# A change to a kernel

A Trainium2 kernel in raw Bass. Each change is traced through the code before it is run; then its result is given, and at the end why.

## The inputs

From the reference program:

~~~python
kernel_name = 'mk_seq_preln_d1_jaxref_r4_332231'
_drawn_inputs = setup_inputs
def setup_inputs(seed: int=0):
    np.random.seed(seed)
    _w = jnp.asarray
    def _L0_attn_setup():
        import jax, jax.numpy as jnp
        import numpy as np
        B, S, QD = (2, 1024, 512)
        H, D = (32, 64)
        INNER = H * D
        key = jax.random.key(seed)
        ks = jax.random.split(key, 6)
        scale = 1.0 / np.sqrt(QD)
        return {'hidden_states': jax.random.normal(ks[0], (B, S, QD), dtype=jnp.float32), 'Wq': jax.random.normal(ks[1], (QD, INNER), dtype=jnp.float32) * scale, 'Wk': jax.random.normal(ks[2], (QD, INNER), dtype=jnp.float32) * scale, 'Wv': jax.random.normal(ks[3], (QD, INNER), dtype=jnp.float32) * scale, 'Wo': jax.random.normal(ks[4], (INNER, QD), dtype=jnp.float32) * (1.0 / np.sqrt(INNER)), 'bo': jax.random.normal(ks[5], (QD,), dtype=jnp.float32) * 0.01}
    _L0_attn_in = _L0_attn_setup()
    def _L0_ffn_setup():
        import jax, jax.numpy as jnp
        import numpy as np
        E, TOP_K, D, H = (8, 2, 512, 352)
        B, S = (2, 512)
        key = jax.random.key(seed)
        ks = jax.random.split(key, 8)
        x = jax.random.normal(ks[0], (B, S, D), dtype=jnp.float32)
        gate_w = jax.random.normal(ks[1], (E, D), dtype=jnp.float32) * (1.0 / np.sqrt(D))
        gate_b = jax.random.normal(ks[2], (E,), dtype=jnp.float32) * 0.01
        bias = jnp.zeros((E,), dtype=jnp.float32)
        w1 = jax.random.normal(ks[3], (E, H, D), dtype=jnp.float32) * (1.0 / np.sqrt(D))
        b1 = jax.random.normal(ks[4], (E, H), dtype=jnp.float32) * 0.01
        w2 = jax.random.normal(ks[5], (E, D, H), dtype=jnp.float32) * (1.0 / np.sqrt(H))
        b2 = jax.random.normal(ks[6], (E, D), dtype=jnp.float32) * 0.01
        return {'x': x, 'gate_w': gate_w, 'gate_b': gate_b, 'bias': bias, 'w1': w1, 'b1': b1, 'w2': w2, 'b2': b2}
    _L0_ffn_in = _L0_ffn_setup()
    _d = {'L0_attn_hidden_states': _L0_attn_in['hidden_states'], 'L0_attn_Wq': _L0_attn_in['Wq'], 'L0_attn_Wk': _L0_attn_in['Wk'], 'L0_attn_Wv': _L0_attn_in['Wv'], 'L0_attn_Wo': _L0_attn_in['Wo'], 'L0_attn_bo': _L0_attn_in['bo'], 'L0_ffn_gate_w': _L0_ffn_in['gate_w'], 'L0_ffn_gate_b': _L0_ffn_in['gate_b'], 'L0_ffn_bias': _L0_ffn_in['bias'], 'L0_ffn_w1': _L0_ffn_in['w1'], 'L0_ffn_b1': _L0_ffn_in['b1'], 'L0_ffn_w2': _L0_ffn_in['w2'], 'L0_ffn_b2': _L0_ffn_in['b2']}
    _x0 = _d['L0_attn_hidden_states']
    _d['L0_attn_hidden_states'] = jax.random.normal(jax.random.fold_in(jax.random.key(seed), 1), (1, 2048, 512), dtype=_x0.dtype)
    del _x0
    return _d
def setup_inputs(seed=0):
    import zlib
    import numpy as np
    out = dict(_drawn_inputs(seed))
    spreads = {'L0_ffn_bias': (0.0, 0.1)}
    factors = {'L0_ffn_b1': 8.0, 'L0_ffn_b2': 8.0}
    for name, (base, spread) in spreads.items():
        noise = np.random.default_rng([zlib.crc32(name.encode()), seed]).standard_normal(out[name].shape)
        drawn = base * np.exp(spread * noise) if base else spread * noise
        out[name] = jnp.asarray(drawn.astype(out[name].dtype))
    for name, factor in factors.items():
        out[name] = (out[name] * factor).astype(out[name].dtype)
    return out
~~~

## The kernel

This version passes the check below. Parts that the changes do not touch are left out, as marked.

~~~python
from contextlib import ExitStack
import concourse.bass as bass
from concourse import mybir
F32 = mybir.dt.float32
F32R = mybir.dt.float32r
BF16 = mybir.dt.bfloat16
F16 = mybir.dt.float16
I32 = mybir.dt.int32
U16 = mybir.dt.uint16
U32 = mybir.dt.uint32
ALU = mybir.AluOpType
ACT = mybir.ActivationFunctionType
AX_X = mybir.AxisListType.X
ds = bass.ds
P = 128
T = 2048
D = 512
INNER = 2048
HD = 64
NT = T // P
FB = D // P
CW = 512
NC = INNER // CW
# ... lines 24 to 26 left out
E = 8
H = 352
EH = E * H
HB = 3
HR = H - 2 * P
W1T = EH // P
NS = T * 2 // P + E - 1
# ... lines 34 to 46 stand in the diff
        assert at + (2 if dt in (BF16, F16, U16) else 4) * cols <= 229344 - BASE, name
        return nc.alloc_sbuf_tensor_at(name, [parts, cols], dt, offset=BASE + at)
# ... lines 49 to 84 left out
    x2 = sb("x2", D, 174 * KB)
# ... lines 86 to 92 stand in the diff
    ident = sb("ident", P, M0)
    ones = sb("ones", P, M0 + 512, F32R)
    neg_ident = sb("neg_ident", P, M0 + 512, F32R)
# ... lines 96 to 118 left out
    slot_token = sb("slot_token", TW, M0 + 7072, I32)
    slot_gate = sb("slot_gate", TW, M0 + 7232)
    tile_expert = sb("tile_expert", TW, M0 + 7392, I32)
    b1T = sb("b1T", HB * E, M0 + 7552)
    b2T = sb("b2T", FB * E, M0 + 7712)
    zero = sb("zero", D, 198 * KB)
    zero16 = sb("zero16", D, 198 * KB + 512, U16)
    w1_hi = sb("w1_hi", FB * EH, 0, F32R)
    w1_lo = sb("w1_lo", FB * EH, 44 * KB, F32R)
    w2_hi = sb("w2_hi", E * HB * D, 88 * KB, F32R)
    w2_lo = sb("w2_lo", E * HB * D, 136 * KB, F32R)
# ... lines 130 to 137 left out
    meta_in = sb("meta_in", 2 * P, M0 + 3072)
    R2 = 196 * KB
    used = [R2]
    def small_sb(name, cols, dt=F32):
        at_ = used[0]
# ... lines 143 to 152 left out
    before = small_sb("before", P, BF16)
# ... lines 154 to 160 left out
    slot_i = [small_sb(f"slot_i{b}", 2, I32) for b in range(2)]
    vals = [small_sb(f"vals{b}", 4) for b in range(2)]
# ... lines 163 to 165 left out
    meta_row = sb("meta_row", 1, M0 + 8000, I32)
# ... lines 167 to 173 left out
    add_after = sb("add_after", NS, M0 + 6656, I32)
# ... lines 175 to 189 stand in the diff
        def sem(name):
            return ctx.enter_context(nc.semaphore(name))
        pA = pb("pA", 4)
        pK = pb("pK", 2)
        pT = pb("pT", 1)
        pX = pb("pX", 1)
# ... lines 196 to 205 left out
        s_wq = [sem(f"s_wq{i}") for i in range(NC)]
# ... lines 207 to 230 left out
        wk_lo_ready = sem("wk_lo_ready")
# ... lines 232 to 265 left out
        xn2_ready = sem("xn2_ready")
        xp_ready = sem("xp_ready")
        s_xr = sem("s_xr")
        xr_zeroed = sem("xr_zeroed")
        zero_early = sem("zero_early")
        s_xr_last = sem("s_xr_last")
        dots_done = sem("dots_done")
# ... lines 273 to 276 left out
        dump_stored = sem("dump_stored")
# ... lines 278 to 287 left out
        w_put = sem("w_put")
        w_hi_ready = sem("w_hi_ready")
        w_lo_ready = sem("w_lo_ready")
        neg_ready = sem("neg_ready")
        w_sub_put = sem("w_sub_put")
        w_act_ready = sem("w_act_ready")
        meta_filled = sem("meta_filled")
        s_meta = [sem(f"s_meta{i}") for i in range(2)]
        s_metain = sem("s_metain")
# ... lines 297 to 305 left out
        experts_ready = sem("experts_ready")
        after_ready = sem("after_ready")
        meta_put = sem("meta_put")
        ids_ready = sem("ids_ready")
        far_ready = sem("far_ready")
# ... lines 311 to 317 stand in the diff
        gT_hi_ready = sem("gT_hi_ready")
        gT_lo_ready = sem("gT_lo_ready")
        h_put = sem("h_put")
        h_ready = sem("h_ready")
# ... lines 322 to 326 left out
        y_ready = sem("y_ready")
        w1_rows = w1.rearrange("e h d -> (e h) d")
        WSTEPS = W1T + E * HB
        w_bank = lambda k: (pK, pK, pA, pA, pA, pA)[k % 6][:, (0, 1, 0, 1, 2, 3)[k % 6] * 512:((0, 1, 0, 1, 2, 3)[k % 6] + 1) * 512]
        PE_STEPS = [*range(4), 11, 15, 19, 22, 25, 31, 37]
        W1_SUBS = sum(k < W1T for k in PE_STEPS)
        DVE_STEPS = [k for k in range(WSTEPS) if k not in PE_STEPS]
        def w_step(k, w1_to, w2_to, bank):
# ... lines 335 to 339 left out
            at_ = (e * HB + hb) * D
# ... lines 341 to 351 left out
        blocks = lambda a: a[:, :].rearrange("p (f n) -> p f n", f=FB)
# ... lines 353 to 362 stand in the diff
                sp.dma_start(wk_in[:, :].rearrange("p (f n) -> p f n", f=FB),
                             Wk[:, c * CW:(c + 1) * CW].rearrange("(f p) n -> p f n", p=P)).then_inc(s_wk, 16)
# ... lines 365 to 373 left out
                    sp.dma_start(gw_in[:, :], gate_w).then_inc(s_b, 16)
# ... lines 375 to 395 stand in the diff
            def load_pair(n, b):
                sp.dma_start(wv_in[:, b * D:(b + 1) * D].rearrange("p (f n) -> p f n", f=FB),
                             Wv[:, ds(n * P, P)].rearrange("(f p) n -> p f n", p=P)).then_inc(s_wv[b], 16)
                sp.dma_start(wo_in[:, b * D:(b + 1) * D], Wo[ds(n * P, P), :]).then_inc(s_wv[b], 16)
            load_pair(0, 0)
            load_pair(1, 1)
            sp.wait_ge(wk_lo_ready, NC * FB)
            load_wq(0)
            sp.wait_ge(xnT_ready, NT)
            for g in range(4):
# ... lines 406 to 417 stand in the diff
            def next_wq(c):
# ... lines 419 to 479 left out
            sp.wait_ge(q_put, NC * NT - 1)
            load_w1(14, 15, s_w1b)
            sp.wait_ge(q_put, NC * NT)
# ... lines 483 to 485 left out
            sp.wait_ge(dots_done, E * (NT - 2))
            load_w1(17, W1T, s_w1c)
            sp.wait_ge(o_put, NC * NT)
# ... lines 489 to 493 left out
            sp.wait_ge(w_sub_put, 4)
            load_w2(3)
# ... lines 496 to 517 stand in the diff
            sp.wait_ge(s_add[1], 16 * (NS // 2))
            sp.wait_ge(x2_stored, 16 * NT)
            sp.wait_ge(dump_stored, 16)
        @block.gpsimd
        def _(pool):
# ... lines 523 to 577 left out
            pool.wait_ge(dump_stored, 16)
            pool.affine_select(before[:, :], ones_b[:, :], pattern=[[1, P]], base=0, channel_multiplier=-1,
# ... lines 580 to 586 stand in the diff
            def step(r, i, ins):
# ... lines 588 to 590 left out
            def put_mask(r, b, stored):
# ... lines 592 to 597 left out
                if stored is not None:
                    pool.wait_ge(s_meta[b], stored)
                    pool.nop(nofuse=True)
                pool.tensor_copy(vals[b][:, :].rearrange("p (c v) -> p c v", v=2)[:, :, 0],
                                 idp[:, ds(r, 1)].to_broadcast([P, 2]))
# ... lines 603 to 614 stand in the diff
                pool.wait_ge(slot_ready, r + 1)
                step(r, 4, pool.tensor_tensor(pair2(prod), pair2(hot[b]), over2(slot8[b]), ALU.mult))
                step(r, 5, pool.tensor_tensor(pair2(prod)[:, :, 0:4], pair2(prod)[:, :, 0:4], pair2(prod)[:, :, 4:8], ALU.add))
# ... lines 618 to 655 stand in the diff
                    other = pool.value_load(add_after[0:1, i - 1:i], min_val=16, max_val=16 * NS)
                if i == NS - 1:
                    last = pool.value_load(add_last[0:1, 0:1], min_val=16, max_val=16 * NS)
# ... lines 659 to 662 left out
                if i >= 3:
                    pool.wait_ge(s_add[1 - i % 2], other)
                    pool.nop(nofuse=True)
# ... lines 666 to 672 stand in the diff
            def put_b2(e):
                pool.tensor_copy(w2_in[e][:, :].rearrange("p (f n) -> p f n", f=FB)[:, :, H:H + 1],
                                 b2T[:, e * FB:(e + 1) * FB].unsqueeze(2)).then_inc(b2_put, 1)
# ... lines 676 to 681 stand in the diff
            def tab(ins):
                tabled[0] += 1
                ins.then_inc(table_step, 1)
                pool.wait_ge(table_step, tabled[0])
# ... lines 686 to 690 left out
            pool.wait_ge(qs_ready, NC * NT)
            pool.wait_ge(o_put, NC * NT)
            pool.wait_ge(x2_stored, 16 * NT)
            pool.wait_ge(dots_done, E * (NT - 2))
# ... lines 695 to 699 left out
            tab(pool.tensor_scalar(spare, tiles_of, -1.0, float(EROWS), ALU.mult, ALU.add))
            row8 = small[:, 4 * E:5 * E].unsqueeze(1)
# ... lines 702 to 714 stand in the diff
            tab(pool.tensor_copy(padt[:, :].unsqueeze(2), by8(cmp[:, :])[:, :, 0:1]))
            pool.tensor_scalar(tile_expert[:, :], padt[:, :], float(E - 1), None, ALU.min).then_inc(experts_ready, 1)
            pool.wait_ge(w_put, W1T)
# ... lines 718 to 723 stand in the diff
            tab(pool.tensor_tensor(same[:, :], padt[:, 1:TW], padt[:, 0:NS], ALU.subtract))
            tab(pool.tensor_scalar(same[:, :], same[:, :], 0.0, None, ALU.is_equal))
            tab(pool.tensor_tensor(same2[:, 0:1], padt[:, NS - 1:NS], padt[:, NS - 3:NS - 2], ALU.subtract))
# ... lines 727 to 734 left out
            pool.tensor_copy(add_after[:, :], same[:, :]).then_inc(after_ready, 1)
            pool.wait_ge(after_ready, 1)
            pool.wait_ge(ids_ready, 1)
            for i in range(NS):
                add_out(i)
            pool.wait_ge(s_add[0], 16 * (NS // 2 + 1))
            pool.wait_ge(s_add[1], 16 * (NS // 2))
            pool.dma_reset()
        @block.scalar
        def _(act):
            def split_wk(c, b):
# ... lines 746 to 749 left out
                at_ = (c * FB + b) * CW
# ... lines 751 to 954 left out
            def put_xn2T(t):
# ... lines 956 to 961 stand in the diff
                act_qs(m, c % 2)
            act_unit(8, 0)
            act_qx(3, 1)
            act_unit(9, 1)
# ... lines 966 to 971 stand in the diff
            act_qx(4, 0)
# ... lines 973 to 982 left out
            act_qs(13, 1)
# ... lines 984 to 989 stand in the diff
                for c in range(NC):
# ... lines 991 to 994 left out
                    act_qsT(m - 1, (c - 1) % 2)
# ... lines 996 to 1007 stand in the diff
                nc.scalar.copy(dst, src).then_inc(w_hi_ready, 1)
            def w_act_lo(k):
                act.wait_ge(w_sub_put, PE_STEPS.index(k) + 1)
                src, rows, dst = w_step(k, w1_lo, w2_lo, w_bank(k))
                nc.scalar.copy(dst, src).then_inc(w_act_ready, 1)
            act.wait_ge(o_put, NC * NT)
# ... lines 1014 to 1020 left out
            w_hi(4)
            w_act_lo(2)
# ... lines 1023 to 1082 stand in the diff
                dve.wait_ge(sqrt_ready, n + 1)
                nc.vector.reciprocal(rs[:, 1:2], rs[:, 0:1]).then_inc(rstd_step, 1)
                dve.wait_ge(rstd_step, 4 * n + 1)
                nc.vector.tensor_scalar(rs[:, 2:3], mv[:, 1:2], EPS, rs[:, 1:2], ALU.add, ALU.mult).then_inc(rstd_step, 1)
                dve.wait_ge(rstd_step, 4 * n + 2)
                nc.vector.tensor_scalar(rs[:, 3:4], rs[:, 2:3], rs[:, 1:2], -0.5, ALU.mult, ALU.mult).then_inc(rstd_step, 1)
                dve.wait_ge(rstd_step, 4 * n + 3)
                nc.vector.tensor_scalar(rs[:, 4:5], rs[:, 3:4], 1.5, rs[:, 1:2], ALU.add, ALU.mult).then_inc(rstd_step, 1)
# ... lines 1091 to 1104 left out
            def lo(dst, src, hi):
                return nc.vector.tensor_tensor(dst, src, f(hi), ALU.subtract)
            def split_wk(c, b):
                dve.wait_ge(wk_hi_ready, c * FB + b + 1)
                at_ = (c * FB + b) * CW
# ... lines 1110 to 1234 left out
            def dve_qsT(m, b):
                dve.wait_ge(qsT_hi_ready, m + 1)
                s = slice(b * CW, (b + 1) * CW)
                lo(qsT_lo[:, s], pA[:, (2 + b) * 512:(3 + b) * 512], qsT_hi[:, s]).then_inc(qsT_lo_ready, 1)
            def dve_qx(t, b):
                dve.wait_ge(xnT_hi_ready, t + (NC * NT + 1))
                s = slice(b * D, (b + 1) * D)
                lo(xnT_lo[:, s], xnT_in[:, :], xnT_hi[:, s]).then_inc(xnT_lo_ready, 1)
# ... lines 1243 to 1249 left out
            def layernorm2(t):
                newton_rstd(NT + t)
                if not (isinstance(t, int) and t == 0):
                    dve.wait_ge(xp_ready, t)
                    dve.wait_ge(xn2T_put, 1)
                normalize(xn2[:, :], x2[:, :]).then_inc(xn2_ready, 1)
            def dots(t, first, last):
# ... lines 1257 to 1268 stand in the diff
                    dve.wait_ge(score_put, 1 if t == 0 else 2)
                    s, dots_of = scores_pe[:, :], pT[:, 0:E]
                else:
                    dve.wait_ge(dots_done, E * t)
# ... lines 1273 to 1284 left out
                nc.vector.tensor_copy(topi[:, ds(t * E, E)], topi8[:, :]).then_inc(top_kept, 1)
# ... lines 1286 to 1391 left out
            dots(NT - 2, 4, E)
# ... lines 1393 to 1405 stand in the diff
                c8 = by8(cmp[:, 0:E * E])
# ... lines 1407 to 1412 left out
                v.tensor_tensor(c8, by8(tri8[:, :]), many(tiles_of, E), ALU.mult).then_inc(tiles_step, 1)
# ... lines 1414 to 1416 left out
            lo_steps(0, 6)
            put_scores(NT - 1)
# ... lines 1419 to 1431 stand in the diff
            def put_gates():
# ... lines 1433 to 1447 stand in the diff
                    dve.wait_ge(y_put, i - 1)
                v.tensor_copy(hT_hi[b][:, :], hT).then_inc(hT_hi_ready, 1)
                dve.wait_ge(hT_hi_ready, i + 1)
                lo(hT_lo[b][:, :], hT, hT_hi[b][:, :]).then_inc(hT_lo_ready, 1)
            def dve_y(i, b, added):
# ... lines 1453 to 1490 stand in the diff
                nc.tensor.matmul(dst, lhs[0], rhs[0], start=start, stop=False)
                nc.tensor.matmul(dst, lhs[0], rhs[1], start=False, stop=False)
                return nc.tensor.matmul(dst, lhs[1], rhs[0], start=False, stop=stop)
            def two(pair, at, n):
                return (pair[0][:, at:at + n] if isinstance(at, int) else pair[0][:, ds(at, n)],
                        pair[1][:, at:at + n] if isinstance(at, int) else pair[1][:, ds(at, n)])
# ... lines 1497 to 1750 left out
            def subtract_hi(k):
                pe.wait_ge(w_hi_ready, k + 1)
                raw(k, False)
                dst, rows, hi = w_step(k, w1_hi, w2_hi, w_bank(k))
# ... lines 1755 to 1781 left out
            def meta_transpose():
                pe.wait_ge(s_metain, 16)
                m = meta_in[0:TW, :].rearrange("p (r v) -> p r v", v=2)
                nc.tensor.transpose(pX[:, 0:TW], m[:, :, 0], ident[0:TW, 0:TW])
                nc.tensor.transpose(pX[:, TW:2 * TW], m[:, :, 1], ident[0:TW, 0:TW]).then_inc(meta_put, 1)
            for k in range(16, WSTEPS - 2):
# ... lines 1788 to 1806 stand in the diff
                    last = nc.tensor.transpose(pX[0:w, n * P:(n + 1) * P], h_in[:, n * P:n * P + w], ident[:, :])
# ... lines 1808 to 1820 stand in the diff
                return pe.value_load(tile_expert[0:1, ds(i, 1)], min_val=0, max_val=E - 1)
# ... lines 1822 to 1842 stand in the diff
            pe_y(NS - 1, 0, expert(NS - 1))
# ... lines 1844 to 1861 left out
~~~

## The check

Each version is built for the chip and then run in the instruction-level simulator with its race detector on. The run must end, and the outputs must be finite and agree with the reference within bounds. A version can fail by a data race, a semaphore race, a deadlock, NaN or inf, wrong values, a read of memory that it has not written, or a refusal by the build. The simulator fills memory that was never written with NaN and refuses most reads of bytes that still belong to an earlier tile.

## Change 1, to the kernel above

~~~diff
--- before.py
+++ after.py
@@ -34,13 +34,15 @@
 TW = NS + 1
 EROWS = T // P + 1
 MROWS = E * EROWS + 1
+ZROWS = -(-MROWS // 10)
+ZEROED = 10 * ZROWS
 FAR = 1e30
 EPS = 1e-5
 KB = 1024
 BASE = 16512
 def block_kernel(nc, x, Wq, Wk, Wv, Wo, bo, gate_w, gate_b, gbias, w1, b1, w2, b2, out):
     xnT_dram = nc.dram_tensor("xnT_dram", (NT, P, D), F32, kind="Internal").ap()
-    xr_dram = nc.dram_tensor("xr_dram", (MROWS * P, 2 * D), U16, kind="Internal").ap()
+    xr_dram = nc.dram_tensor("xr_dram", (ZEROED * P, 2 * D), U16, kind="Internal").ap()
     meta_dram = nc.dram_tensor("meta_dram", (MROWS * P, 2), F32, kind="Internal").ap()
     meta_rows = meta_dram.rearrange("(r p) v -> r (p v)", p=P)
     def sb(name, cols, at, dt=F32, parts=P):
@@ -86,7 +88,7 @@
     xn2 = sb("xn2", D, 176 * KB)
     xp = sb("xp", 2 * D, 178 * KB, U16)
     xp_last = sb("xp_last", 2 * D, 180 * KB, U16)
-    gprod = sb("gprod", D, 201 * KB)
+    gprod = [sb("gprod0", D, 201 * KB), sb("gprod1", D, 198 * KB)]
     gw_b = sb("gw_b", 5 * D, 180 * KB)
     gw_late = sb("gw_late", 3 * D, 190 * KB)
     M0 = 200 * KB
@@ -175,15 +177,15 @@
     add_last = sb("add_last", 1, M0 + 6976, I32)
     far = sb("far", TW, M0 + 6816)
     gate_e = sb("gate_e", TW, M0 + 7840)
-    gT_hi = sb("gT_hi", D, 184 * KB, F32R)
-    gT_lo = sb("gT_lo", D, 186 * KB, F32R)
-    gx = sb("gx", D, 188 * KB)
-    h_in = sb("h_in", H, 190 * KB)
-    hT_hi = [sb("hT_hi0", HB * P, 190 * KB + 1408, F32R), sb("hT_hi1", HB * P, M0 + 5120, F32R)]
-    hT_lo = [sb("hT_lo0", HB * P, 190 * KB + 2944, F32R), sb("hT_lo1", HB * P, 190 * KB + 4480, F32R)]
-    xgT = [sb(f"xgT{b}", 2 * D, (196 + 2 * b) * KB, U16) for b in range(2)]
-    y_last = sb("y_last", D, 198 * KB)
-    y = sb("y", 2 * D, M0 + 1024)
+    gT_hi = [sb(f"gT_hi{b}", D, (184 + 4 * b) * KB, F32R) for b in range(2)]
+    gT_lo = [sb(f"gT_lo{b}", D, (186 + 4 * b) * KB, F32R) for b in range(2)]
+    gx = [sb(f"gx{b}", D, (186 + 4 * b) * KB) for b in range(2)]
+    h_in = sb("h_in", H, 192 * KB)
+    hT_hi = [sb("hT_hi0", HB * P, 192 * KB + 1408, F32R), sb("hT_hi1", HB * P, M0 + 5120, F32R)]
+    hT_lo = [sb("hT_lo0", HB * P, 192 * KB + 2944, F32R), sb("hT_lo1", HB * P, 192 * KB + 4480, F32R)]
+    xgT = sb("xgT", 2 * D, M0 + 1024, U16)
+    y = [sb("y0", D, 198 * KB), sb("y1", D, M0 + 3072)]
+    y_last = sb("y_last", D, 188 * KB)
     with ExitStack() as ctx:
         def pb(name, n=1):
             return ctx.enter_context(nc.psum_tensor(name, [P, n * 512], F32))
@@ -311,7 +313,8 @@
         tanh_ready = sem("tanh_ready")
         gates_ready = sem("gates_ready")
         hT_ones = sem("hT_ones")
-        s_xt = [sem(f"s_xt{i}") for i in range(2)]
+        s_xt = sem("s_xt")
+        rows_ready = sem("rows_ready")
         rec_lo = sem("rec_lo")
         rec_hi = sem("rec_hi")
         s_add = [sem(f"s_add{i}") for i in range(2)]
@@ -353,10 +356,11 @@
         gw_bank = (pA[:, 0:512], pA[:, 512:1024], gw_late[:, 2 * D:3 * D])
         m_bank = lambda n: pA[:, 0:512] if isinstance(n, int) and n >= NP - 4 else pX[:, :]
         halves = lambda a: a[:, :].rearrange("p (a n) -> p a n", a=2)
-        y_bank = lambda i: pA[:, (i - (NS - 2)) * 512:(i - (NS - 3)) * 512] if isinstance(i, int) and i >= NS - 2 else pK[:, 512:1024]
+        h_bank = (pK[:, 0:H], pA[:, 0:H])
+        y_bank = (pK[:, 512:1024], pA[:, 512:1024])
         hT = pT[:, 0:HB * P]
         planes = lambda a: a[:, :].rearrange("p (h n) -> p h n", h=2)
-        words = lambda a: a[:, :].bitcast(U16).rearrange("p (n h) -> p h n", h=2)
+        words = lambda a: a.bitcast(U16).rearrange("p (n h) -> p h n", h=2)
         @block.sync
         def _(sp):
             def load_wk(c):
@@ -375,21 +379,9 @@
             sp.dma_start(bo_b[:, :], bo.partition_broadcast(P)).then_inc(s_small, 16)
             sp.dma_start(gb_b[:, :], gate_b.partition_broadcast(P)).then_inc(s_small, 16)
             sp.dma_start(gb2_b[:, :], gbias.partition_broadcast(P)).then_inc(s_small, 16)
-            def zero_rows(first, last):
-                for e in range(first, last):
-                    sp.dma_start(xr_dram[e * EROWS * P:(e + 1) * EROWS * P, :].rearrange("(p r) (h n) -> p (r h) n", p=P, h=2),
-                                 zero16[:, :].unsqueeze(1).to_broadcast([P, 2 * EROWS, D])).then_inc(xr_zeroed, 16)
-            sp.wait_ge(wk_lo_ready, FB)
-            load_wk(1)
-            sp.wait_ge(zero_early, 1)
-            zero_rows(0, 3)
-            sp.wait_ge(wk_lo_ready, 2 * FB)
-            load_wk(2)
-            zero_rows(3, 6)
-            sp.dma_start(xr_dram[E * EROWS * P:MROWS * P, :].rearrange("p (h n) -> p h n", h=2),
-                         zero16[:, :].unsqueeze(1).to_broadcast([P, 2, D])).then_inc(xr_zeroed, 16)
-            sp.wait_ge(wk_lo_ready, 3 * FB)
-            load_wk(3)
+            for c in range(1, NC):
+                sp.wait_ge(wk_lo_ready, c * FB)
+                load_wk(c)
             def load_wq(c):
                 sp.dma_start(wk_in[:, :].rearrange("p (f n) -> p f n", f=FB),
                              Wq[:, c * CW:(c + 1) * CW].rearrange("(f p) n -> p f n", p=P)).then_inc(s_wq[c], 16)
@@ -406,12 +398,13 @@
                 sp.dma_start(xnT_dram[4 * g:4 * g + 4].rearrange("t p n -> p t n"),
                              xnT[:, 4 * g * D:4 * (g + 1) * D].rearrange("p (t n) -> p t n", t=4)
                              ).then_inc(xnT_stored, 16)
-            zero_rows(6, E)
-            sp.wait_ge(xr_zeroed, 16 * (E + 1))
+            sp.wait_ge(zero_early, 1)
             with sp.Fori(1, NP // 2 - 2) as h:
                 for b in range(2):
                     sp.wait_ge(m_put, 2 * h + (b - 1))
                     load_pair(2 * h + b, b)
+                    sp.dma_start(xr_dram[ds((2 * h + (b - 2)) * (ZROWS * P), ZROWS * P), :].rearrange("(p r) (h n) -> p (r h) n", p=P, h=2),
+                                 zero16[:, :].unsqueeze(1).to_broadcast([P, 2 * ZROWS, D])).then_inc(xr_zeroed, 16)
             def last_pair(n):
                 sp.wait_ge(m_put, n - 1)
                 load_pair(n, n % 2)
@@ -496,22 +489,21 @@
             sp.wait_ge(xn2T_put, 2)
             sp.wait_ge(x2_stored, 16 * NT)
             sp.wait_ge(xp_ready, NT)
-            sp.wait_ge(s_xr, 32 * (NT - 1))
             load_w2(5)
             sp.wait_ge(w_put, W1T)
             sp.wait_ge(w_sub_put, W1_SUBS)
-            sp.wait_ge(s_metain, 16)
             for e in range(6, E):
                 load_w2(e)
             def load_tile(i):
-                if i >= 2:
-                    sp.wait_ge(rec_lo, i - 1)
-                    sp.wait_ge(rec_hi, i - 1)
+                if i >= 1:
+                    sp.wait_ge(rec_lo, i)
+                    sp.wait_ge(rec_hi, i)
                 row = sp.value_load(meta_row[i:i + 1, 0:1], min_val=0, max_val=MROWS - 1)
-                sp.dma_start_transpose(xgT[i % 2][:, :].rearrange("p (c n) -> p c n", n=P),
-                                       xr_dram[ds(row * P, P), :]).then_inc(s_xt[i % 2], 16)
-            sp.wait_ge(experts_ready, 1)
+                sp.dma_start_transpose(xgT[:, :].rearrange("p (c n) -> p c n", n=P),
+                                       xr_dram[ds(row * P, P), :]).then_inc(s_xt, 16)
+            sp.wait_ge(s_xr, 32 * (NT - 1))
             sp.wait_ge(s_xr_last, 32)
+            sp.wait_ge(rows_ready, 1)
             for i in range(NS):
                 load_tile(i)
             sp.wait_ge(s_add[0], 16 * (NS // 2 + 1))
@@ -580,7 +572,7 @@
                                compare_op=ALU.is_gt, fill=0.0).then_inc(r_consts, 1)
             pool.wait_ge(r_consts, 1)
             pool.wait_ge(meta_filled, 32)
-            pool.wait_ge(xr_zeroed, 16 * (E + 1))
+            pool.wait_ge(xr_zeroed, 16 * 10)
             STEPS = 8
             pair2 = lambda a: a[:, :].rearrange("p (c e) -> p c e", c=2)
             over2 = lambda a: a[:, :].unsqueeze(1).to_broadcast([P, 2, E])
@@ -603,12 +595,16 @@
                 pool.tensor_tensor(vals[b][:, 1:2], top[:, ds(r * E + 1, 1)], top[:, ds(r * E, 1)], ALU.subtract)
                 step(r, 3, pool.tensor_tensor(vals[b][:, 3:4], top[:, ds(r * E, 1)], top[:, ds(r * E + 1, 1)], ALU.subtract))
             def put_rows(r, b):
-                rows = xp_last if isinstance(r, int) and r == NT - 1 else xp
+                rows = xp_last if isinstance(r, int) and r == NT - 2 else xp
                 pool.wait_ge(xp_ready, r + 1)
                 pool.nop(nofuse=True)
                 for c in range(2):
                     pool.indirect_dma_start(xr_dram, bass.IndirectOffsetOnAxis(slot_i[b][:, c:c + 1].bitcast(U32), 0),
-                                            rows[:, :], None).then_inc(s_xr_last if rows is xp_last else s_xr, 16)
+                                            rows[:, :], None).then_inc(s_xr_last if isinstance(r, int) and r == NT - 1 else s_xr, 16)
+            def put_meta(b):
+                for c in range(2):
+                    pool.indirect_dma_start(meta_dram, bass.IndirectOffsetOnAxis(slot_i[b][:, c:c + 1].bitcast(U32), 0),
+                                            vals[b][:, 2 * c:2 * c + 2], None).then_inc(s_meta[b], 16)
             def put_slots(r, b):
                 pool.wait_ge(mask_ready, r + 1)
                 pool.tensor_tensor(cum[1 - b][:, :], cum[b][:, :], mask[b][:, :], ALU.add).then_inc(cum_ready, 1)
@@ -618,38 +614,22 @@
                 step(r, 6, pool.tensor_tensor(pair2(prod)[:, :, 0:2], pair2(prod)[:, :, 0:2], pair2(prod)[:, :, 2:4], ALU.add))
                 step(r, 7, pool.tensor_tensor(pair2(prod)[:, :, 0:1], pair2(prod)[:, :, 0:1], pair2(prod)[:, :, 1:2], ALU.add))
                 step(r, 8, pool.tensor_copy(slot_i[b][:, :].unsqueeze(2), pair2(prod)[:, :, 0:1]))
+                put_rows(r, b)
                 if not isinstance(r, int) or r < NT - 2:
-                    put_rows(r, b)
-                for c in range(2):
-                    pool.indirect_dma_start(meta_dram, bass.IndirectOffsetOnAxis(slot_i[b][:, c:c + 1].bitcast(U32), 0),
-                                            vals[b][:, 2 * c:2 * c + 2], None).then_inc(s_meta[b], 16)
-            def put_planes(t):
-                last = isinstance(t, int) and t == NT - 1
-                pool.wait_ge(xn2_ready, t + 1)
-                if not (isinstance(t, int) and t == 0 or last):
-                    pool.wait_ge(s_xr, 32 * t)
-                if last:
-                    pool.wait_ge(dots_done, E * (NT - 2))
-                pool.nop(nofuse=True)
-                pool.tensor_copy(planes(xp_last if last else xp), words(xn2)).then_inc(xp_ready, 1)
+                    put_meta(b)
             put_xb(1)
             put_xb(2)
-            put_planes(0)
             put_mask(0, 0, None)
             put_slots(0, 0)
             put_xb(3)
-            put_planes(1)
             put_mask(1, 1, None)
             put_slots(1, 1)
             with pool.Fori(2, NT // 2) as h:
                 for b in range(2):
-                    put_planes(2 * h + (b - 2))
                     put_mask(2 * h + (b - 2), b, 32 * h - 32)
                     put_xb(2 * h + b)
                     put_slots(2 * h + (b - 2), b)
-            put_planes(NT - 2)
             put_mask(NT - 2, 0, 32 * (NT // 2 - 1))
-            put_planes(NT - 1)
             put_slots(NT - 2, 0)
             def add_out(i):
                 if i >= 3:
@@ -666,7 +646,7 @@
                 elif i >= 1:
                     pool.wait_ge(s_add[1 - i % 2], 16)
                 pool.wait_ge(y_ready, i + 1)
-                rows = y_last[:, :] if i == NS - 1 else y[:, i % 2 * D:(i % 2 + 1) * D]
+                rows = y_last[:, :] if i == NS - 1 else y[i % 2][:, :]
                 pool.indirect_dma_start(out, bass.IndirectOffsetOnAxis(slot_token[:, i:i + 1].bitcast(U32), 0),
                                         rows, None, bounds_check=T - 1, oob_is_err=False,
                                         compute_op=ALU.add).then_inc(s_add[i % 2], 16)
@@ -676,6 +656,7 @@
             pool.wait_ge(q_put, NC * NT)
             put_b2(0)
             put_b2(1)
+            pool.wait_ge(xp_ready, NT)
             put_mask(NT - 1, 1, 32 * (NT // 2 - 1))
             put_slots(NT - 1, 1)
             tabled = [0]
@@ -702,13 +683,9 @@
             tab(pool.tensor_tensor(row8, past.unsqueeze(1), spare.unsqueeze(1), ALU.mult))
             fold(row8, E)
             tab(pool.tensor_tensor(row8[:, :, 0:1], row8[:, :, 0:1], iota_p[:, :].unsqueeze(1), ALU.add))
-            tab(pool.tensor_scalar(meta_row[:, :].unsqueeze(1), row8[:, :, 0:1], float(MROWS - 1), None, ALU.min))
-            put_rows(NT - 2, 0)
+            pool.tensor_scalar(meta_row[:, :].unsqueeze(1), row8[:, :, 0:1], float(MROWS - 1), None, ALU.min).then_inc(rows_ready, 1)
             for b in range(2):
-                pool.wait_ge(s_meta[b], 16 * NT)
-            pool.indirect_dma_start(meta_in[:, :], None, meta_rows, bass.IndirectOffsetOnAxis(meta_row[:, :].bitcast(U32), 0)
-                                    ).then_inc(s_metain, 16)
-            put_rows(NT - 1, 1)
+                put_meta(b)
             tab(pool.tensor_tensor(by8(cmp[:, :]), wide(iota_j[:, :], E), many(up_to, TW), ALU.subtract))
             tab(pool.tensor_scalar(by8(cmp[:, :]), by8(cmp[:, :]), 0.0, None, ALU.is_ge))
             fold(by8(cmp[:, :]), E)
@@ -718,6 +695,11 @@
             pool.wait_ge(w_sub_put, W1_SUBS)
             put_b2(6)
             put_b2(7)
+            pool.wait_ge(rows_ready, 1)
+            for b in range(2):
+                pool.wait_ge(s_meta[b], 16 * NT)
+            pool.indirect_dma_start(meta_in[:, :], None, meta_rows, bass.IndirectOffsetOnAxis(meta_row[:, :].bitcast(U32), 0)
+                                    ).then_inc(s_metain, 16)
             pool.wait_ge(experts_ready, 1)
             tab(pool.iota(add_iota[:, :], pattern=[[16, TW // 2], [0, 2]], base=16, channel_multiplier=0))
             tab(pool.tensor_copy(add_base[:, :], add_iota[:, 0:NS]))
@@ -956,6 +938,14 @@
                 act.wait_ge(xn2T_put, t + 1)
                 act.wait_ge(meta_filled, 32)
                 nc.scalar.copy(xn2T[:, :], pT[:, :]).then_inc(xn2T_ready, 1)
+            def put_planes(t):
+                act.wait_ge(xn2_ready, t + 1)
+                if isinstance(t, int) and t == NT - 2:
+                    act.wait_ge(dots_done, E * t)
+                elif not (isinstance(t, int) and t == 0):
+                    act.wait_ge(s_xr, 32 * t)
+                to = xp_last if isinstance(t, int) and t == NT - 2 else xp
+                nc.scalar.copy(planes(to), words(xn2[:, :])).then_inc(xp_ready, 1)
             def act_unit(m, c):
                 act_q(m, c % 2)
                 act_qsT(m - 1, (c - 1) % 2)
@@ -966,6 +956,7 @@
             sqrt_var(NT)
             act_unit(10, 2)
             put_xn2T(0)
+            put_planes(0)
             sqrt_var(NT + 1)
             act_unit(11, 3)
             act_q(12, 0)
@@ -984,6 +975,7 @@
             act_q(14, 0)
             act_qsT(13, 1)
             sqrt_var(NT + 2)
+            put_planes(1)
             act_qs(14, 0)
             act_unit(15, 3)
             def act_tile(t, b):
@@ -996,12 +988,15 @@
                     if c == 2:
                         sqrt_var(NT + t - 1)
                     act_qs(m, c % 2)
+                    if c == 1:
+                        put_planes(t - 2)
             with act.Fori(2, NT // 2 - 1) as h:
                 for b in range(2):
                     act_tile(2 * h + b, b)
             act_tile(NT - 2, 0)
             act_tile(NT - 1, 1)
             act_qsT(4 * NT - 1, 1)
+            put_planes(NT - 2)
             def w_hi(k):
                 act.wait_ge(w_put, k + 1)
                 src, rows, dst = w_step(k, w1_hi, w2_hi, w_bank(k))
@@ -1023,60 +1018,60 @@
             put_xn2T(1)
             w_hi(5)
             w_act_lo(3)
-            for k in range(6, WSTEPS - 2):
+            for k in range(6, 43):
                 w_hi(k)
                 if k - 2 in PE_STEPS:
                     w_act_lo(k - 2)
             def act_rec(i, b):
-                act.wait_ge(s_xt[b], 16 * (i // 2) + 16 if isinstance(i, int) else 8 * i + (16 - 8 * b))
-                if isinstance(i, int) and i == 0:
-                    act.wait_ge(w_put, WSTEPS)
+                act.wait_ge(s_xt, 16 * i + 16)
+                if isinstance(i, int) and i < 2:
+                    act.wait_ge(w_put, WSTEPS if i else WSTEPS - HB)
                 else:
-                    act.wait_ge(gT_lo_ready, i)
-                nc.scalar.copy(words(gx)[:, 0, :], planes(xgT[b])[:, 0, :]).then_inc(rec_lo, 1)
-            def act_gT(i):
+                    act.wait_ge(h_put, i - 1)
+                nc.scalar.copy(words(gx[b][:, :])[:, 0, :], planes(xgT)[:, 0, :]).then_inc(rec_lo, 1)
+            def act_gT(i, b):
                 act.wait_ge(rec_hi, i + 1)
                 act.wait_ge(rec_lo, i + 1)
-                if not (isinstance(i, int) and i == 0):
-                    act.wait_ge(h_put, i)
-                nc.scalar.copy(gT_hi[:, :], gx[:, :]).then_inc(gT_hi_ready, 1)
-            def act_h(i):
+                nc.scalar.copy(gT_hi[b][:, :], gx[b][:, :]).then_inc(gT_hi_ready, 1)
+            def act_h(i, b):
                 act.wait_ge(h_put, i + 1)
                 if not (isinstance(i, int) and i == 0):
                     act.wait_ge(hT_put, i)
-                nc.scalar.copy(h_in[:, :], pK[:, 0:H]).then_inc(h_ready, 1)
-            def act_silu(i, e):
+                nc.scalar.copy(h_in[:, :], h_bank[b]).then_inc(h_ready, 1)
+            def act_silu(i):
+                e = act.value_load(tile_expert[0:1, ds(i, 1)], min_val=0, max_val=E - 1)
                 act.wait_ge(hT_put, i + 1)
                 if not (isinstance(i, int) and i == 0):
                     act.wait_ge(hT_lo_ready, i)
-                for b in range(HB):
-                    w = min(P, H - b * P)
-                    last = nc.scalar.activation(hT[0:w, b * P:(b + 1) * P], pX[0:w, b * P:(b + 1) * P], ACT.Silu,
-                                                bias=b1T[0:w, ds(b * E + e, 1)])
+                for n in range(HB):
+                    w = min(P, H - n * P)
+                    last = nc.scalar.activation(hT[0:w, n * P:(n + 1) * P], pX[0:w, n * P:(n + 1) * P], ACT.Silu,
+                                                bias=b1T[0:w, ds(n * E + e, 1)])
                 last.then_inc(hT_ready, 1)
-            def act_tile_e(i, b, e=None, last=False):
-                if not last:
-                    act_rec(i + 1, 1 - b)
-                act_h(i)
-                if not last:
-                    act_gT(i + 1)
-                if e is None:
-                    e = act.value_load(tile_expert[0:1, ds(i, 1)], min_val=0, max_val=E - 1)
-                act_silu(i, e)
-            for k in range(WSTEPS - 2, WSTEPS):
-                w_hi(k)
+            def act_expert(i, b):
+                act_h(i, b)
+                if not isinstance(i, int) or i + 2 < NS:
+                    act_rec(i + 2, b)
+                    act_gT(i + 2, b)
+                act_silu(i)
+            w_hi(43)
             act_rec(0, 0)
-            act_gT(0)
+            act_gT(0, 0)
+            w_hi(44)
+            w_hi(45)
+            act_rec(1, 1)
+            act_gT(1, 1)
+            act.wait_ge(experts_ready, 1)
+            act.wait_ge(hT_ones, 2)
+            act_expert(0, 0)
             act.wait_ge(far_ready, 1)
             nc.scalar.activation(gate_e[:, :], far[:, :], ACT.Tanh, scale=0.5).then_inc(tanh_ready, 1)
-            act.wait_ge(experts_ready, 1)
-            act.wait_ge(hT_ones, 2)
-            for i in range(2):
-                act_tile_e(i, i, act.value_load(tile_expert[0:1, i:i + 1], min_val=0, max_val=E - 1))
-            with act.Fori(1, NS // 2) as h:
+            act_expert(1, 1)
+            with act.Fori(1, (NS - 3) // 2) as h:
                 for b in range(2):
-                    act_tile_e(2 * h + b, b)
-            act_tile_e(NS - 1, 0, last=True)
+                    act_expert(2 * h + b, b)
+            for i in range(NS - 3, NS):
+                act_expert(i, i % 2)
         @block.vector
         def _(dve):
             def newton_rstd(n):
@@ -1257,12 +1252,14 @@
                 dve.wait_ge(xn2_ready, t + 1)
                 for e in range(first, last):
                     w = gw_b[:, e * D:(e + 1) * D] if e < 5 else gw_bank[e - 5]
-                    if isinstance(t, int) and t == 1 and e < 1:
+                    if isinstance(t, int) and t == 1 and e == 1:
+                        dve.wait_ge(dump_stored, 16)
+                    elif isinstance(t, int) and t == 1 and e == 0:
                         dve.wait_ge(xn2T_ready, 1)
                         dve.wait_ge(score_put, 1)
                     else:
-                        dve.wait_ge(dots_done, E * t + (e - E))
-                    nc.vector.scalar_tensor_tensor(out=gprod[:, :], in0=xn2[:, :], scalar=1.0, in1=w, op0=ALU.mult,
+                        dve.wait_ge(dots_done, E * t + (e - 1 - E))
+                    nc.vector.scalar_tensor_tensor(out=gprod[e % 2][:, :], in0=xn2[:, :], scalar=1.0, in1=w, op0=ALU.mult,
                                                    op1=ALU.mult, accum_out=scores[:, e:e + 1]).then_inc(dots_done, 1)
             def put_scores(t):
                 if isinstance(t, int) and t in (0, NT - 1):
@@ -1393,13 +1390,17 @@
             put_scores(NT - 2)
             x2_stats(NT - 1)
             layernorm2(NT - 1)
+            dve.wait_ge(xn2_ready, NT)
+            dve.wait_ge(s_xr, 32 * (NT - 2))
+            nc.vector.tensor_copy(planes(xp), words(xn2[:, :])).then_inc(xp_ready, 1)
             def w_lo(k):
                 dve.wait_ge(w_hi_ready, k + 1)
+                if k == 32:
+                    dve.wait_ge(w_sub_put, PE_STEPS.index(31) + 1)
                 src, rows, dst = w_step(k, w1_lo, w2_lo, w_bank(k))
                 hi = w_step(k, w1_hi, w2_hi, w_bank(k))[2]
                 nc.vector.tensor_tensor(dst, src, f(hi), ALU.subtract).then_inc(w_lo_ready, 1)
             v = nc.vector
-            META_AT = 32
             lo_steps = lambda a, b: [w_lo(k) for k in range(a, b) if k in DVE_STEPS]
             def tiles_per_expert():
                 c16 = cmp[:, 0:E * NT].rearrange("p (e k) -> p e k", e=E)
@@ -1419,13 +1420,8 @@
             lo_steps(6, 11)
             put_slot8(NT - 1, 1)
             tiles_per_expert()
-            lo_steps(11, META_AT)
-            dve.wait_ge(meta_put, 1)
-            v.tensor_copy(slot_token[:, :], pX[:, 0:TW]).then_inc(ids_ready, 1)
-            v.tensor_copy(far[:, :], pX[:, TW:2 * TW]).then_inc(far_ready, 1)
-            lo_steps(META_AT, WSTEPS - 2)
+            lo_steps(11, 43)
             def hT_fill():
-                dve.wait_ge(w_put, WSTEPS)
                 v.memset(hT[96:128, 2 * P:3 * P], 0.0).then_inc(hT_ones, 1)
                 dve.wait_ge(hT_ones, 1)
                 v.memset(hT[96:97, 2 * P:3 * P], 1.0).then_inc(hT_ones, 1)
@@ -1433,15 +1429,15 @@
                 dve.wait_ge(tanh_ready, 1)
                 v.tensor_scalar(slot_gate[:, :], gate_e[:, :], -0.5, 0.5, ALU.mult, ALU.add).then_inc(gates_ready, 1)
             def dve_rec(i, b):
-                dve.wait_ge(s_xt[b], 16 * (i // 2) + 16 if isinstance(i, int) else 8 * i + (16 - 8 * b))
-                if isinstance(i, int) and i == 0:
-                    dve.wait_ge(w_put, WSTEPS)
+                dve.wait_ge(s_xt, 16 * i + 16)
+                if isinstance(i, int) and i < 2:
+                    dve.wait_ge(w_put, WSTEPS if i else WSTEPS - HB)
                 else:
-                    dve.wait_ge(gT_lo_ready, i)
-                v.tensor_copy(words(gx)[:, 1, :], planes(xgT[b])[:, 1, :]).then_inc(rec_hi, 1)
-            def dve_gT(i):
+                    dve.wait_ge(h_put, i - 1)
+                v.tensor_copy(words(gx[b][:, :])[:, 1, :], planes(xgT)[:, 1, :]).then_inc(rec_hi, 1)
+            def dve_gT(i, b):
                 dve.wait_ge(gT_hi_ready, i + 1)
-                lo(gT_lo[:, :], gx[:, :], gT_hi[:, :]).then_inc(gT_lo_ready, 1)
+                lo(gT_lo[b][:, :], gx[b][:, :], gT_hi[b][:, :]).then_inc(gT_lo_ready, 1)
             def dve_hT(i, b):
                 dve.wait_ge(hT_ready, i + 1)
                 if not (isinstance(i, int) and i < 2):
@@ -1453,38 +1449,45 @@
                 dve.wait_ge(y_put, i + 1)
                 if not (isinstance(i, int) and i < 2):
                     dve.wait_ge(s_add[b], added)
-                v.tensor_scalar(y[:, b * D:(b + 1) * D], y_bank(i), slot_gate[:, ds(i, 1)], None,
-                                ALU.mult).then_inc(y_ready, 1)
+                v.tensor_scalar(y[b][:, :], y_bank[b], slot_gate[:, ds(i, 1)], None, ALU.mult).then_inc(y_ready, 1)
             dve_rec(0, 0)
-            for k in range(WSTEPS - 2, WSTEPS):
-                w_lo(k)
-            dve_gT(0)
+            w_lo(43)
+            dve_gT(0, 0)
+            w_lo(44)
+            dve_rec(1, 1)
+            w_lo(45)
+            dve_gT(1, 1)
             hT_fill()
+            dve.wait_ge(meta_put, 1)
+            v.tensor_copy(slot_token[:, :], pX[:, 0:TW]).then_inc(ids_ready, 1)
+            v.tensor_copy(far[:, :], pX[:, TW:2 * TW]).then_inc(far_ready, 1)
+            dve.wait_ge(after_ready, 1)
+            for i in range(2):
+                dve_rec(i + 2, i)
+                dve_gT(i + 2, i)
+                dve_hT(i, i)
             put_gates()
-            dve_rec(1, 1)
-            dve_gT(1)
-            dve_hT(0, 0)
-            dve_rec(2, 0)
-            dve_gT(2)
-            dve_hT(1, 1)
             dve.wait_ge(gates_ready, 1)
-            dve.wait_ge(after_ready, 1)
             for i in range(2, 4):
-                dve_rec(i + 1, 1 - i % 2)
-                dve_gT(i + 1)
-                dve_y(i - 2, i % 2, 0)
-                dve_hT(i, i % 2)
-            with dve.Fori(2, NS // 2) as h:
+                dve_rec(i + 2, i - 2)
+                dve_gT(i + 2, i - 2)
+                dve_y(i - 2, i - 2, 0)
+                dve_hT(i, i - 2)
+            with dve.Fori(2, (NS - 3) // 2) as h:
                 for b in range(2):
-                    dve_rec(2 * h + (b + 1), 1 - b)
-                    dve_gT(2 * h + (b + 1))
+                    dve_rec(2 * h + (b + 2), b)
+                    dve_gT(2 * h + (b + 2), b)
                     dve_y(2 * h + (b - 2), b, 16 * h - 16)
                     dve_hT(2 * h + b, b)
-            dve_y(NS - 3, 0, 16 * (NS // 2) - 16)
-            dve_hT(NS - 1, 0)
-            dve_y(NS - 2, 1, 16 * (NS // 2) - 16)
+            for i in range(NS - 3, NS):
+                if i + 2 < NS:
+                    dve_rec(i + 2, i % 2)
+                    dve_gT(i + 2, i % 2)
+                dve_y(i - 2, i % 2, 16 * ((i - 2) // 2))
+                dve_hT(i, i % 2)
+            dve_y(NS - 2, 1, 16 * ((NS - 2) // 2))
             dve.wait_ge(y_put, NS)
-            v.tensor_scalar(y_last[:, :], y_bank(NS - 1), slot_gate[:, NS - 1:NS], None, ALU.mult).then_inc(y_ready, 1)
+            v.tensor_scalar(y_last[:, :], y_bank[0], slot_gate[:, NS - 1:NS], None, ALU.mult).then_inc(y_ready, 1)
         @block.tensor
         def _(pe):
             def three(dst, lhs, rhs, start, stop):
@@ -1788,19 +1791,21 @@
                 w_transpose(k)
                 if k - 2 in PE_STEPS:
                     subtract_hi(k - 2)
-                if k == 35:
-                    meta_transpose()
-            def pe_h(i, e):
+            def pe_h(i, b, e):
                 pe.wait_ge(gT_lo_ready, i + 1)
-                if not (isinstance(i, int) and i < 1):
-                    pe.wait_ge(h_ready, i)
+                if isinstance(i, int) and i < 2:
+                    pe.wait_ge(w_lo_ready, DVE_STEPS.index(44 if i else 42) + 1)
+                else:
+                    pe.wait_ge(h_ready, i - 1)
                 for n in range(FB):
-                    last = three(pK[:, 0:H], two((gT_hi, gT_lo), n * P, P), two((w1_hi, w1_lo), e * H + n * EH, H),
+                    last = three(h_bank[b], two((gT_hi[b], gT_lo[b]), n * P, P), two((w1_hi, w1_lo), e * H + n * EH, H),
                                  n == 0, n == FB - 1)
                 last.then_inc(h_put, 1)
             def pe_hT(i):
                 pe.wait_ge(h_ready, i + 1)
-                if not (isinstance(i, int) and i < 1):
+                if isinstance(i, int) and i == 0:
+                    pe.wait_ge(far_ready, 1)
+                else:
                     pe.wait_ge(hT_ready, i)
                 for n in range(HB):
                     w = min(P, H - n * P)
@@ -1808,13 +1813,16 @@
                 last.then_inc(hT_put, 1)
             def pe_y(i, b, e):
                 pe.wait_ge(hT_lo_ready, i + 1)
-                if not (isinstance(i, int) and (i == 0 or i >= NS - 2)):
-                    pe.wait_ge(y_ready, i)
+                if isinstance(i, int) and i < 2:
+                    pe.wait_ge(w_lo_ready, len(DVE_STEPS))
+                    pe.wait_ge(w_act_ready, len(PE_STEPS))
+                else:
+                    pe.wait_ge(y_ready, i - 1)
                 for n in range(HB):
                     w = min(P, W2C - n * P)
                     hs = (hT_hi[b][0:w, n * P:(n + 1) * P], hT_lo[b][0:w, n * P:(n + 1) * P])
                     at_ = e * (HB * D) + n * D
-                    last = three(y_bank(i), hs, (w2_hi[0:w, ds(at_, D)], w2_lo[0:w, ds(at_, D)]),
+                    last = three(y_bank[b], hs, (w2_hi[0:w, ds(at_, D)], w2_lo[0:w, ds(at_, D)]),
                                  n == 0, n == HB - 1)
                 last.then_inc(y_put, 1)
             def expert(i):
@@ -1822,21 +1830,22 @@
             for k in range(WSTEPS - 2, WSTEPS):
                 w_transpose(k)
             pe.wait_ge(experts_ready, 1)
-            first_expert = expert(0)
-            pe.wait_ge(w_lo_ready, len(DVE_STEPS) - 2)
-            pe.wait_ge(w_act_ready, len(PE_STEPS))
-            pe_h(0, first_expert)
+            pe_h(0, 0, expert(0))
+            meta_transpose()
+            pe_h(1, 1, expert(1))
             pe_hT(0)
-            pe_h(1, expert(1))
-            pe.wait_ge(w_lo_ready, len(DVE_STEPS))
             pe_hT(1)
-            with pe.Fori(1, NS // 2) as h:
+            for i in range(2, 4):
+                pe_h(i, i % 2, expert(i))
+                pe_y(i - 2, i % 2, expert(i - 2))
+                pe_hT(i)
+            with pe.Fori(2, NS // 2) as h:
                 for b in range(2):
                     i = 2 * h + b
-                    pe_h(i, expert(i))
+                    pe_h(i, b, expert(i))
                     pe_y(2 * h + (b - 2), b, expert(2 * h + (b - 2)))
                     pe_hT(i)
-            pe_h(NS - 1, expert(NS - 1))
+            pe_h(NS - 1, 0, expert(NS - 1))
             pe_y(NS - 3, 0, expert(NS - 3))
             pe_hT(NS - 1)
             pe_y(NS - 2, 1, expert(NS - 2))
~~~

### Trace

1. Hunks in order.
- `ZROWS`, `ZEROED` added; `xr_dram` grows.
- `gprod` becomes two buffers: M0+1024 and 198 KB.
- `gT_hi`, `gT_lo`, `gx` doubled; `h_in`, `hT_hi0`, `hT_lo0` and `hT_lo1` moved; `xgT` single at M0+1024; `y0` at 198 KB, `y1` at M0+3072, `y_last` at 188 KB.
- `s_xt` single, `rows_ready` new; `h_bank`, `y_bank` are pairs of pK/pA banks.
- sp: zeroing moved into the `m_put` loop; `load_tile` gated by `rows_ready`.
- pool: `put_planes` removed; `put_rows` uses `xp_last` for row 14 and `s_xr_last` for row 15; the last two `put_meta` and the meta gather moved.
- act: `put_planes` for 0..14, two-ahead expert pipeline.
- dve: `dots` with alternating `gprod`, planes of tile 15 into `xp`, new expert order.
- PE: `meta_transpose` after `pe_h(0)`, alternating banks.

2. Zeroing. MROWS = 8*17+1 = 137, ZROWS = 14, ZEROED = 140. The pool wait of 16*10 needs ten DMAs. `Fori(1, NP // 2 - 2)` with NP = 16 (the 2048 inner columns in 128s; its definition is left out) gives h = 1..5 and block indices 0..9. Each block has 14*128 rows, ending at 1792*10 = 140*128, inside the tensor. The source is [128, 28, 512], as is the destination. `sp.wait_ge(zero_early, 1)` precedes the reads of `zero16`. Closed.

3. Layout. `gx[b]` and `gT_lo[b]` share (186+4b) KB. Does the subtract destroy its input? `lo(gT_lo[b], gx[b], gT_hi[b])` is same-address elementwise, and `act_gT` has read `gx` before `gT_hi_ready`. `dve_rec(i)` for i ≥ 2 waits `h_put, i - 1`, so PE has finished tile i-2. From 192 KB: 1408+1536+1536+1536 = 6016 bytes, ending below 198 KB. This crosses R2 at 196 KB, where `slot_i` and `vals` live. The first write there is in `dve_hT`, after `after_ready`; pool reaches that only past `s_meta` 16*NT, and `s_xt` follows sp's waits on `s_xr` and `s_xr_last`. Closed for those readers.

4. `gprod[1]` covers `zero` and `zero16`. Its first write is at t = 1, e = 1, after `dve.wait_ge(dump_stored, 16)`. Whether that also implies `xr_zeroed` depends on omitted lines, which hold the dump's issue. Left open. Within `dots`, `E * t + (e - 1 - E)` at t = 1, e = 2 is 1, so `gprod[0]` was finished; at t = 2, e = 0 it is 7. Closed.

5. Planes on act. Order: `put_planes(0)`, `(1)`, then h = 2..6 gives tiles 4..13 with planes 2..11, then 12, 13, then 14; dve does 15. In `act_tile(4)`, plane 2 is at c == 1 and needs `xn2_ready` 3; its `sqrt_var(NT + 2)` was issued before. It needs `s_xr` 64, from pool rows 0 and 1. `layernorm2(3)` needs `xp_ready` 3 and the sqrt at c == 2, after plane 2. No cycle appears in the printed lines. The copy of U16 values is exact.

6. The tail of `s_xr`. For t = 1..13 the writer of the planes executes `act.wait_ge(s_xr, 32 * t)` before it increments `xp_ready`. So row r is scattered only after rows 0..r-1 have landed, and one row's increments are in flight at a time. For t = 14 the branch taken is `act.wait_ge(dots_done, E * t)`, 112, with no wait on `s_xr`. It writes `xp_last` at 180 KB, formerly `gw_b`; all dots of tile 14 are complete, so that write is safe. It then makes `xp_ready` 15.
Pool `put_rows(14, 0)` waits only for `xp_ready` 15 and issues two DMAs, which increment `s_xr` since only r == NT - 1 selects `s_xr_last`. Its total runs from 448 to 480.

7. Who waits on 448? The vector engine: `dve.wait_ge(s_xr, 32 * (NT - 2))`, then `tensor_copy(planes(xp), ...)`. It must mean that row 13's two scatters have finished reading `xp`. Is row 13 known to be complete before row 14 is issued? After row 13, pool issues `put_meta(1)`, then `put_mask(14, 0, 224)`. `s_meta[0]` 224 covers even rows 0..12, not row 13, and counts metadata rather than `s_xr`. `put_slots(14)` waits on mask, slot and step semaphores for computation. act's previous `s_xr` wait, for plane 13, was 416, which covers rows 0..12. Neither `s_meta[0]` nor act's wait covers row 13.

8. Could dve's wait precede the row 14 increments? `layernorm2(NT - 1)` itself waits `xp_ready` 15, for which row 14 waits too. If nothing else holds row 14 back, its DMAs may be in flight before or around the dve wait. The Trainium skill's DMA page says that DMAs on one queue are not ordered in completion, and that two in flight sharing a semaphore can fill each other's count. With row 14 in flight before that wait, `s_xr` = 448 can be reached with, say, 420 from rows 0..13 and 28 from row 14. dve would then overwrite `xp` while row 13's scatter reads it.
In the version before, plane 14 waited `s_xr` 448 and row 14 was scattered later, so no partial count met other increments. sp's wait for 480 is the full total and is sound.

9. Expert order. `s_xt` has one transfer at a time: `load_tile(i)` waits `rec_lo` and `rec_hi` i. WSTEPS = 46; the banks of steps 42..45 are pK0, pK1, pA0, pA1. `pe_h(0)` waits for step 42, `pe_h(1)` for 44, and `pe_y` for everything. NS = 39: act runs 0, 1, then 2..35, then 36..38; `act_rec` reaches 38 at i = 36. dve runs 4..35 and the tail; at i = 36, y(34) waits `s_add[0]` 272 = 17 adds, correct. `y_last` overlays `gT_hi1`, which is dead after h(37). Closed.

10. Meta path. PE `meta_transpose` follows `pe_h(0)`; dve copies pX after `meta_put`, and `pe_hT(0)` waits `far_ready`. `ids_ready` feeds pool, and `after_ready` feeds dve. `act_expert(0)` can pass `act_gT(2)` once dve has `after_ready`; `tanh_ready` is needed only after `dve_hT(1)`, which needs `act_expert(1)`, placed after the tanh. No cycle. `y1` overwrites `meta_in` only after the transposes. Closed.
`xgT` at M0+1024 is now written before the pool tables end; whether table scratch lies there is in omitted lines.

11. Weighing. The strongest finding is step 8: the 448 wait on `s_xr` may be met by row 14's increments. The accompanying `xp` overwrite would be its data-race consequence, but the semaphore ambiguity would be met first, at the wait. Values could still come out right on a benign schedule, and a checker that treats one queue's DMAs as ordered would let it pass. The open places in steps 4 and 10 add some risk of a plain data race. The forecast is a semaphore race.

Verdict before the run: it fails with a semaphore race (chance of passing: 36 in 100).

### Result

The version passed the check. It also gave the right result on a Trainium2 chip.

## Why change 1 passed

A near version failed with a data race:

~~~text
RaceCondition: Single-core race (core 0)
WRITE(w2_lo_134) without proper synchronization with prior op READ(w2_in3_160) which is PE instruction #3860, but this WRITE is only synchronized with PE instructions through #3855.
Prior Instruction I-9153 :  PE Matmult wait:S[w_hi_ready]>=32 out=[dt.float32@pK_set+512:[[1024, 128], [1, 128]]] in=[dt.float32@ident_98_set:[[128, 128], [1, 128]], dt.float32@w2_in3_160_set:[[1412, 128], [1, 128]]] start_tensor_calc=True stop_tensor_calc=False is_transpose=True tile_size=(128, 128) tile_position=(0, 0) 
[cut]
~~~

From that version to this one:

~~~diff
--- before.py
+++ after.py
@@ -1396,4 +1396,6 @@
             def w_lo(k):
                 dve.wait_ge(w_hi_ready, k + 1)
+                if k == 32:
+                    dve.wait_ge(w_sub_put, PE_STEPS.index(31) + 1)
                 src, rows, dst = w_step(k, w1_lo, w2_lo, w_bank(k))
                 hi = w_step(k, w1_hi, w2_hi, w_bank(k))[2]
~~~

The weak place is `w_lo(32)`. Earlier, `lo_steps(11, META_AT)` with `META_AT = 32` was followed by `dve.wait_ge(meta_put, 1)`, and PE ran `meta_transpose()` at `k == 35`, after `subtract_hi(31)` at k = 33. That wait incidentally held step 32 behind PE's second read for step 31. The change moves the meta work and runs `lo_steps(11, 43)` straight through.

The remaining wait, `w_hi_ready` 33, proves only that `w_transpose(32)` is done. PE then runs `w_transpose(33)` and `subtract_hi(31)`, whose `raw(31, False)` reads the input again.

W1T = 22, so step 31 is expert 3, hb 0, in `w2_in3`. Step 32 writes `w2_lo`. The message shows that pair: PE's read of `w2_in3`, waiting `w_hi_ready` >= 32 (`k + 1` for k = 31), and a `w2_lo` write synchronized only through an earlier PE instruction. That the two share bytes comes from the message.

The added `dve.wait_ge(w_sub_put, PE_STEPS.index(31) + 1)` is a wait for 10. `w_act_lo(31)` waits for the same count before it copies that step's difference out of its bank, so the count stands for the finished subtraction, although its increment is not printed. The deciding rule, that a write over bytes PE still reads needs a wait covering that read, comes from the message.

The trace in hindsight. Step 8 went wrong: "`s_xr` = 448 can be reached with, say, 420 from rows 0..13 and 28 from row 14." The Trainium skill's DMA page allows such mixed counts for DMAs in flight together, but step 11 turned that possibility into the checker's first failure while admitting a checker might order one queue's DMAs. The simulator accepted this wait. The passing version does not have the pattern, though the pass and one correct chip run alone would not prove that. Row 14 is issued only after `mask_ready` and `slot_ready` 15 and all dots of tile 14, and dve signals `slot_ready` 15 only behind its wait for 448 (`put_slot8(NT - 2, 0)` stands after it), so row 14 does not overlap row 13.

No step visited `w_lo`. Step 1 omitted both the removed `META_AT` wait and the added `if k == 32:`. Asking what `meta_put` had also ordered, with PE's order of `w_transpose(32)`, `w_transpose(33)`, `subtract_hi(31)`, would have found the real risk and its guard before the run.

To carry over. When a change moves a wait out of an engine's stream, list every earlier read by the signalling engine that the wait also covered, and find the new wait that covers each one before bytes are reused. A mix of counts from DMAs of one queue is no ground for forecasting a checker failure where the later DMAs are issued only after the wait has passed: look for what holds them back.
